# A change to a kernel

A Trainium2 kernel in Tile for eight cores. Each change is traced through the code before it is run; then its result is given, and at the end why.

## The inputs

From the reference program:

~~~python
kernel_name = 'mk_adj_preln_d1_adj_r2_febfc6'
_drawn_inputs = setup_float32
def setup_float32(seed: int=0):
    np.random.seed(seed)
    _w = jnp.asarray
    def _rec_inputs():
        import jax
        import jax.numpy as jnp
        _gk = jax.random.key(0)
        x = -0.0005207 + 1.001 * jax.random.normal(jax.random.fold_in(_gk, 1), (4096, 128), jnp.float32)
        _w = (1.0 + jnp.arange(4096, dtype=jnp.float32)) ** (-0.5)
        _w = _w / _w.mean()
        _pij = jnp.clip(0.000976562 * _w[:, None] * _w[None, :], 0.0, 1.0)
        _a = jax.random.uniform(jax.random.fold_in(_gk, 2), (4096, 4096)) < _pij
        _a = jnp.logical_or(_a, jnp.eye(4096, dtype=bool))
        _af = _a.astype(jnp.float32)
        adj = _af
        return (x, adj)
    x, adj = _rec_inputs()
    def _L0_gnn_setup():
        import jax, jax.numpy as jnp
        import numpy as np
        EPS = 1e-08
        NEG = -10000000000.0
        def _l2norm(v):
            n = jnp.sqrt(jnp.sum(v * v, axis=-1, keepdims=True))
            return v / jnp.maximum(n, EPS)
        key = jax.random.key(0)
        k1, k2, k3 = jax.random.split(key, 3)
        N, M, D = (4096, 4096, 128)
        x = jax.random.normal(k1, (N, D), dtype=jnp.float32)
        y = jax.random.normal(k2, (M, D), dtype=jnp.float32)
        adj = (jax.random.uniform(k3, (N, M)) < 0.02).astype(jnp.float32)
        adj = adj.at[jnp.arange(N), jnp.arange(N) % M].set(1.0)
        return {'x': x, 'y': y, 'adj': adj}
    _L0_gnn_all = _L0_gnn_setup()
    _L0_gnn_in = {k: v for k, v in _L0_gnn_all.items() if k in ('y',)}
    del _L0_gnn_all
    return {'x': x, 'adj': adj, 'L0_gnn_y': _L0_gnn_in['y']}
def setup_float32(seed=0):
    import zlib
    import numpy as np
    out = dict(_drawn_inputs(seed))
    spreads = {}
    factors = {}
    for name, (base, spread) in spreads.items():
        noise = np.random.default_rng([zlib.crc32(name.encode()), seed]).standard_normal(out[name].shape)
        drawn = base * np.exp(spread * noise) if base else spread * noise
        out[name] = jnp.asarray(drawn.astype(out[name].dtype))
    for name, factor in factors.items():
        out[name] = (out[name] * factor).astype(out[name].dtype)
    return out
def setup_inputs():
    return {k: jnp.asarray(v).astype(jnp.bfloat16) for k, v in setup_float32(0).items()}
~~~

## The kernel

This version passes the check below.

~~~python
from concourse import mybir
from concourse.masks import make_identity
from concourse.kernels.custom_comms.mesh import tile_mesh_allgather_device
BF = mybir.dt.bfloat16
F32 = mybir.dt.float32
ALU = mybir.AluOpType
ACTF = mybir.ActivationFunctionType
N, D, R = 4096, 128, 8
Q = N // R
J = Q // 128
T = N // 128
NY = 4
TY = T // NY
NA = 8
TA = T // NA
def input_shard_spec():
    return {
        "x": (("core_a", "core_b", "hbm"), None),
        "adj": (("core_a", "core_b", "hbm"), None),
    }
def kernel(tc, ins, outs):
    nc = tc.nc
    with (
        tc.sbuf_pool(name="const", bufs=1) as cp,
        tc.sbuf_pool(name="work", bufs=10) as wp,
        tc.psum_pool(name="ps_acc", bufs=1) as pacc,
        tc.psum_pool(name="ps_s", bufs=3) as pss,
        tc.psum_pool(name="ps_m", bufs=2) as psm,
    ):
        with tc.manual_schedule():
            body(tc, nc, ins["x"], ins["adj"], ins["L0_gnn_y"], outs[0], cp, wp, pacc, pss, psm)
def body(tc, nc, x, adj, y, out, cp, wp, pacc, pss, psm):
    x_sb = cp.tile([128, J, D], BF, name="x_sb")
    kT = [cp.tile([128, 1, TY * 128], BF, name=f"kT{c}") for c in range(NY)]
    adjT = [cp.tile([128, TA, Q], BF, name=f"adjT{c}") for c in range(NA)]
    yb = [cp.tile([128, TY, D + 1], BF, name=f"yb{c}") for c in range(NY)]
    nc.sync.dma_start(out=x_sb[:], in_=x[:, :].rearrange("(p j) d -> p j d", j=J))
    def load_y(c):
        nc.sync.dma_start_transpose(out=kT[c][:], in_=y[c * TY * 128:(c + 1) * TY * 128, :])
    def load_adj(c):
        nc.sync.dma_start_transpose(out=adjT[c][:], in_=adj[:, c * TA * 128:(c + 1) * TA * 128])
    load_y(0)
    load_y(1)
    load_adj(0)
    load_adj(1)
    load_y(2)
    load_adj(2)
    load_adj(3)
    load_y(3)
    for a in range(4, NA):
        load_adj(a)
    nc.scalar.preload_act_table_set("natural_log_exp_and_others")
    zeros = cp.tile([128, Q], BF, name="zeros")
    nc.vector.memset(zeros[:], 0.0)
    ident = cp.tile([128, 128], BF, name="ident")
    make_identity(nc, ident[:])
    ones = cp.tile([128, 1], BF, name="ones")
    nc.gpsimd.memset(ones[:], 1.0)
    mean_w = cp.tile([128, 128], F32, name="mean_w")
    nc.gpsimd.memset(mean_w[:], 0.5 / N)
    half = cp.tile([128, TY], F32, name="half")
    nc.gpsimd.memset(half[:], -0.5)
    for c in range(NY):
        nc.gpsimd.memset(yb[c][:, :, D:D + 1], 1.0)
    st = cp.tile([128, J, 6], F32, name="st")
    mv = cp.tile([128, J, 2], F32, name="mv")
    veps = cp.tile([128, J], F32, name="veps")
    vs = cp.tile([128, J], F32, name="vs")
    ss = cp.tile([128, J], F32, name="ss")
    lnq = cp.tile([128, J], F32, name="lnq")
    rq = cp.tile([128, J], F32, name="rq")
    cc = cp.tile([128, J, D], BF, name="cc")
    cs = cp.tile([128, J, D], BF, name="cs")
    qn = cp.tile([128, J, D], BF, name="qn")
    qT = cp.tile([128, 128, J], BF, name="qT")
    sq = [cp.tile([128, TY * 128], BF, name=f"sq{c}") for c in range(NY)]
    ssk = pacc.tile([128, T], F32, name="ssk")
    ssm = cp.tile([128, T], F32, name="ssm")
    lnk = cp.tile([128, TY], F32, name="lnk")
    rk = cp.tile([128, T], F32, name="rk")
    accA = pacc.tile([128, 2, D + 1], F32, name="accA")
    accB = pacc.tile([128, 2, D + 1], F32, name="accB")
    acc = [accA[:, 0], accA[:, 1], accB[:, 0], accB[:, 1]]
    yps = {}
    def warm(n):
        w = pss.tile([128, Q], F32, name="s_ps", tag="s")
        for _ in range(n):
            nc.tensor.matmul(w[:], zeros[:, 0:128], zeros[:], start=True, stop=True)
    def square(c, eng, lo=0, hi=TY):
        s = slice(lo * 128, hi * 128)
        eng.tensor_mul(sq[c][:, s], kT[c][:, 0, s], kT[c][:, 0, s])
    def key_sums(c, lo=0, hi=TY):
        for u in range(lo, hi):
            t = c * TY + u
            nc.tensor.matmul(ssk[:, t:t + 1], sq[c][:, u * 128:(u + 1) * 128], ones[:], start=True, stop=True)
        s = slice(c * TY + lo, c * TY + hi)
        nc.vector.tensor_scalar_max(ssm[:, s], ssk[:, s], 1e-16)
        return s
    def key_norms(c, lo=0, hi=TY):
        s = key_sums(c, lo, hi)
        nc.gpsimd.tensor_tensor(rk[:, s], ssm[:, s], half[:, 0:hi - lo], ALU.pow)
    def y_transpose(c, lo=0, hi=TY):
        if lo == 0:
            yps[c] = psm.tile([128, TY, 128], BF, name="yps", tag="m")
        for u in range(lo, hi):
            nc.tensor.transpose(yps[c][:, u, :], kT[c][:, 0, u * 128:(u + 1) * 128], ident[:])
    warm(8)
    for j in range(J):
        nc.vector.bn_stats(st[:, j, :], x_sb[:, j, :])
    for j in range(J):
        nc.vector.bn_aggr(mv[:, j, :], st[:, j, :])
    for j in range(J):
        nc.vector.tensor_scalar(cc[:, j, :], x_sb[:, j, :], mv[:, j, 0:1], 0.0, ALU.subtract, ALU.max)
        nc.scalar.activation(cs[:, j, :], cc[:, j, :], ACTF.Square, accum_out=ss[:, j:j + 1])
    nc.vector.tensor_scalar_add(veps[:], mv[:, :, 1], 1e-5)
    h0 = TY // 2
    square(0, nc.gpsimd, 0, h0)
    square(0, nc.vector, h0, TY)
    nc.vector.tensor_scalar_mul(vs[:], veps[:], 1e-16)
    nc.vector.tensor_max(ss[:], ss[:], vs[:])
    nc.scalar.activation(lnq[:], ss[:], ACTF.Ln, scale=65536.0)
    nc.scalar.activation(rq[:], lnq[:], ACTF.Exp, scale=-0.5)
    y_transpose(0)
    s0 = key_sums(0)
    nc.scalar.activation(lnk[:], ssm[:, s0], ACTF.Ln)
    nc.scalar.activation(rk[:, s0], lnk[:], ACTF.Exp, scale=-0.5)
    y_transpose(1)
    warm(2)
    square(1, nc.vector, 0, h0)
    qps = pss.tile([128, 2 * J, 128], BF, name="qps", tag="s")
    for j in range(J):
        if j < 3:
            nc.vector.tensor_scalar(qn[:, j, :], cc[:, j, :], rq[:, j:j + 1], 256.0, ALU.mult, ALU.mult)
        else:
            nc.scalar.activation(rq[:, j:j + 1], rq[:, j:j + 1], ACTF.Copy, scale=256.0)
            nc.scalar.activation(qn[:, j, :], cc[:, j, :], ACTF.Copy, scale=rq[:, j:j + 1])
    for j in range(J):
        nc.tensor.transpose(qps[:, j, :], qn[:, j, :], ident[:])
    qv = qT[:].rearrange("d p j -> d j p")
    nc.vector.tensor_copy(qv[:, :, 0:64], qps[:, 0:J, 0:64])
    nc.scalar.activation(qv[:, :, 64:128], qps[:, 0:J, 64:128], ACTF.Copy)
    warm(1)
    nc.vector.tensor_copy(yb[0][:, :, 0:D], yps.pop(0)[:])
    qTf = qT[:].rearrange("d p j -> d (p j)")
    es, ps_ = {}, {}
    def scores(t):
        s_ps = pss.tile([128, Q], F32, name="s_ps", tag="s")
        u = t % TY
        nc.tensor.matmul(s_ps[:], kT[t // TY][:, 0, u * 128:(u + 1) * 128], qTf, start=True, stop=True)
        e = wp.tile([128, Q], BF, name="e")
        nc.scalar.activation(e[:], s_ps[:], ACTF.Exp, scale=rk[:, t:t + 1])
        es[t] = e
    def mask(t):
        p = wp.tile([128, 128, J], BF, name="p")
        nc.vector.tensor_mul(p[:].rearrange("k p j -> k (p j)"), es.pop(t)[:], adjT[t // TA][:, t % TA, :])
        ps_[t] = p
    def pv(t, js=range(J)):
        p = ps_[t]
        for j in js:
            nc.tensor.matmul(acc[j], p[:, :, j], yb[t // TY][:, t % TY, :],
                             start=(t == 0 and j % 2 == 0), stop=(t == T - 1), skip_group_check=True)
    def y_evac(c):
        nc.vector.tensor_copy(yb[c][:, :, 0:D], yps.pop(c)[:])
    base = cp.tile([128, J, D], F32, name="base")
    rstd = cp.tile([128, J], F32, name="rstd")
    ysum = cp.tile([128, TA, D], F32, name="ysum")
    ymean = cp.tile([128, D], F32, name="ymean")
    def residual(j):
        nc.vector.scalar_tensor_tensor(base[:, j, :], cc[:, j, :], rstd[:, j:j + 1], x_sb[:, j, :], ALU.mult, ALU.add)
    def sum_y(c, i):
        v = yb[c][:, i * TA:(i + 1) * TA, 0:D]
        if c == 0 and i == 0:
            nc.gpsimd.tensor_copy(ysum[:], v)
        else:
            nc.gpsimd.tensor_add(ysum[:], ysum[:], v)
    def mean_y():
        nc.gpsimd.tensor_add(ysum[:, 0:2], ysum[:, 0:2], ysum[:, 2:4])
        nc.gpsimd.tensor_add(ysum[:, 0], ysum[:, 0], ysum[:, 1])
        ymb = psm.tile([128, D], F32, name="ymb", tag="m")
        nc.tensor.matmul(ymb[:], mean_w[:], ysum[:, 0], start=True, stop=True)
        nc.vector.tensor_copy(ymean[:], ymb[:])
    square_at = {5: 2, 16: 3}
    norms_at = {6: 2, 17: 3}
    yt_at = {7: (2, 0, 4), 8: (2, 4, 8), 18: (3, 0, 4), 19: (3, 4, 8)}
    evac_at = {2: 1, 10: 2, 21: 3}
    sum_at = {1: (0, 0), 2: (0, 1), 4: (1, 0), 7: (1, 1), 10: (2, 0), 11: (2, 1), 21: (3, 0), 22: (3, 1)}
    square(1, nc.vector, h0, TY)
    scores(0)
    scores(1)
    key_norms(1)
    nc.gpsimd.tensor_tensor(rstd[:], veps[:], half[:, 0:J], ALU.pow)
    nc.gpsimd.tensor_scalar_mul(rstd[:], rstd[:], 0.5)
    TAIL = 3
    for t in range(T):
        if t + 2 < T:
            scores(t + 2)
        if t in square_at:
            square(square_at[t], nc.vector)
        if t in norms_at:
            key_norms(norms_at[t])
        mask(t)
        if t in evac_at:
            y_evac(evac_at[t])
        if t in yt_at:
            y_transpose(*yt_at[t])
        if 0 < t <= T - TAIL:
            pv(t - 1)
        if t in sum_at:
            sum_y(*sum_at[t])
        if 12 <= t < 12 + J:
            residual(t - 12)
        if t == 26:
            mean_y()
    for js in ((0, 1), (2, 3)):
        for t in range(T - TAIL, T):
            pv(t, js)
    mine = cp.tile([128, J * D], BF, name="mine")
    every = cp.tile([128, R, J * D], BF, name="every")
    z = cp.tile([128, J], F32, name="z")
    r = cp.tile([128, J], F32, name="r")
    base2 = cp.tile([128, J, D], F32, name="base2")
    for i, a in enumerate((accA, accB)):
        s = slice(2 * i, 2 * i + 2)
        nc.vector.tensor_scalar(r[:, s], a[:, :, D], 1e-6, 2.0, ALU.max, ALU.mult)
        nc.vector.tensor_scalar(z[:, s], a[:, :, D], 1e-6, None, ALU.is_lt)
        nc.vector.reciprocal(r[:, s], r[:, s])
        for j in (2 * i, 2 * i + 1):
            nc.vector.scalar_tensor_tensor(base2[:, j, :], ymean[:], z[:, j:j + 1], base[:, j, :], ALU.mult, ALU.add)
        for j in (2 * i, 2 * i + 1):
            nc.vector.scalar_tensor_tensor(mine[:, j * D:(j + 1) * D], acc[j][:, 0:D], r[:, j:j + 1], base2[:, j, :], ALU.mult, ALU.add)
    tile_mesh_allgather_device(tc, every[:], mine[:], "R p f -> S p R f", replica_groups=[list(range(8))])
    nc.sync.dma_start(out=out[:, :].rearrange("(r p j) d -> p r (j d)", p=128, j=J), in_=every[:])
~~~

## The check

Each version is built for the chip and then run in the instruction-level simulator with its race detector on. The run must end, and the outputs must be finite and agree with the reference within bounds. A version can fail by a data race, a semaphore race, a deadlock, NaN or inf, wrong values, a read of memory that it has not written, or a refusal by the build. The simulator fills memory that was never written with NaN and refuses most reads of bytes that still belong to an earlier tile. Tile gives a tile its slot at its first write; tiles of one tag take their slots in the order in which the code first writes them, while other ready work may be reordered; a deadlock over slots is found when the kernel is built. The race detector takes semaphore waits and drains, with what follows from them, as order. Queue order serves between TensorE's matmuls and transposes, except in the row-tile case below; on another engine it does not order a compute instruction's write after an earlier compute instruction's read, whatever the distance. It also counts as data races, when nothing orders them, two engines on one PSUM bank and 32-partition quadrant, reads included; two matmuls from different row tiles of one tiling mode into one bank and quadrant; and two Pool instructions in which different Q7 cores both read or both write the same 16 partitions, the cores being counted from each operand's start partition. A wait on an engine's compute instruction covers its earlier compute instructions. Most reads of SBUF or PSUM bytes last written under another tensor's name are refused, padding included.

## Change 1, to the kernel above

~~~diff
--- before.py
+++ after.py
@@ -1,3 +1,4 @@
+import math
 from concourse import mybir
 from concourse.masks import make_identity
 from concourse.kernels.custom_comms.mesh import tile_mesh_allgather_device
@@ -13,6 +14,8 @@
 TY = T // NY
 NA = 8
 TA = T // NA
+LAG = [4, 3, 2, 1]
+TINY = 2.0 ** -60
 def input_shard_spec():
     return {
         "x": (("core_a", "core_b", "hbm"), None),
@@ -39,15 +42,9 @@
         nc.sync.dma_start_transpose(out=kT[c][:], in_=y[c * TY * 128:(c + 1) * TY * 128, :])
     def load_adj(c):
         nc.sync.dma_start_transpose(out=adjT[c][:], in_=adj[:, c * TA * 128:(c + 1) * TA * 128])
-    load_y(0)
-    load_y(1)
-    load_adj(0)
-    load_adj(1)
-    load_y(2)
-    load_adj(2)
-    load_adj(3)
-    load_y(3)
-    for a in range(4, NA):
+    for c in range(NY):
+        load_y(c)
+    for a in range(NA):
         load_adj(a)
     nc.scalar.preload_act_table_set("natural_log_exp_and_others")
     zeros = cp.tile([128, Q], BF, name="zeros")
@@ -57,11 +54,15 @@
     ones = cp.tile([128, 1], BF, name="ones")
     nc.gpsimd.memset(ones[:], 1.0)
     mean_w = cp.tile([128, 128], F32, name="mean_w")
-    nc.gpsimd.memset(mean_w[:], 0.5 / N)
+    nc.gpsimd.memset(mean_w[:], TINY / N)
+    fall = cp.tile([128, D + 1], BF, name="fall")
+    nc.gpsimd.memset(fall[:, D:D + 1], 2.0 * TINY)
+    ln256 = cp.tile([128, 1], F32, name="ln256")
+    nc.gpsimd.memset(ln256[:], 8 * math.log(2.0))
     half = cp.tile([128, TY], F32, name="half")
     nc.gpsimd.memset(half[:], -0.5)
     for c in range(NY):
-        nc.gpsimd.memset(yb[c][:, :, D:D + 1], 1.0)
+        nc.gpsimd.memset(yb[c][:, :, D:D + 1], 2.0)
     st = cp.tile([128, J, 6], F32, name="st")
     mv = cp.tile([128, J, 2], F32, name="mv")
     veps = cp.tile([128, J], F32, name="veps")
@@ -111,36 +112,34 @@
         nc.vector.bn_aggr(mv[:, j, :], st[:, j, :])
     for j in range(J):
         nc.vector.tensor_scalar(cc[:, j, :], x_sb[:, j, :], mv[:, j, 0:1], 0.0, ALU.subtract, ALU.max)
-        nc.scalar.activation(cs[:, j, :], cc[:, j, :], ACTF.Square, accum_out=ss[:, j:j + 1])
+        if j < 3:
+            nc.scalar.activation(cs[:, j, :], cc[:, j, :], ACTF.Square, accum_out=ss[:, j:j + 1])
     nc.vector.tensor_scalar_add(veps[:], mv[:, :, 1], 1e-5)
+    nc.vector.scalar_tensor_tensor(cs[:, 3, :], cc[:, 3, :], 1.0, cc[:, 3, :], ALU.mult, ALU.mult, accum_out=ss[:, 3:4])
+    nc.vector.tensor_scalar_mul(vs[:], veps[:], 1e-16)
     h0 = TY // 2
     square(0, nc.gpsimd, 0, h0)
-    square(0, nc.vector, h0, TY)
-    nc.vector.tensor_scalar_mul(vs[:], veps[:], 1e-16)
     nc.vector.tensor_max(ss[:], ss[:], vs[:])
     nc.scalar.activation(lnq[:], ss[:], ACTF.Ln, scale=65536.0)
-    nc.scalar.activation(rq[:], lnq[:], ACTF.Exp, scale=-0.5)
+    nc.scalar.activation(rq[:], lnq[:], ACTF.Exp, scale=-0.5, bias=ln256[:])
+    square(0, nc.vector, h0, TY)
     y_transpose(0)
-    s0 = key_sums(0)
-    nc.scalar.activation(lnk[:], ssm[:, s0], ACTF.Ln)
-    nc.scalar.activation(rk[:, s0], lnk[:], ACTF.Exp, scale=-0.5)
+    key_sums(0, 0, h0)
     y_transpose(1)
     warm(2)
-    square(1, nc.vector, 0, h0)
     qps = pss.tile([128, 2 * J, 128], BF, name="qps", tag="s")
-    for j in range(J):
-        if j < 3:
-            nc.vector.tensor_scalar(qn[:, j, :], cc[:, j, :], rq[:, j:j + 1], 256.0, ALU.mult, ALU.mult)
-        else:
-            nc.scalar.activation(rq[:, j:j + 1], rq[:, j:j + 1], ACTF.Copy, scale=256.0)
-            nc.scalar.activation(qn[:, j, :], cc[:, j, :], ACTF.Copy, scale=rq[:, j:j + 1])
+    nc.scalar.activation(qn[:, 3, :], cc[:, 3, :], ACTF.Copy, scale=rq[:, 3:4])
+    for j in range(3):
+        nc.vector.tensor_scalar(qn[:, j, :], cc[:, j, :], rq[:, j:j + 1], None, ALU.mult)
+    key_sums(0, h0, TY)
     for j in range(J):
         nc.tensor.transpose(qps[:, j, :], qn[:, j, :], ident[:])
-    qv = qT[:].rearrange("d p j -> d j p")
-    nc.vector.tensor_copy(qv[:, :, 0:64], qps[:, 0:J, 0:64])
-    nc.scalar.activation(qv[:, :, 64:128], qps[:, 0:J, 64:128], ACTF.Copy)
+    nc.scalar.activation(lnk[:], ssm[:, 0:TY], ACTF.Ln)
+    nc.scalar.activation(rk[:, 0:TY], lnk[:], ACTF.Exp, scale=-0.5)
+    hp = 64
+    nc.vector.tensor_copy(qT[:, 0:hp, :], qps[:, 0:J, 0:hp].rearrange("d j p -> d p j"))
+    nc.scalar.activation(qT[:, hp:128, :], qps[:, 0:J, hp:128].rearrange("d j p -> d p j"), ACTF.Copy)
     warm(1)
-    nc.vector.tensor_copy(yb[0][:, :, 0:D], yps.pop(0)[:])
     qTf = qT[:].rearrange("d p j -> d (p j)")
     es, ps_ = {}, {}
     def scores(t):
@@ -164,7 +163,8 @@
     base = cp.tile([128, J, D], F32, name="base")
     rstd = cp.tile([128, J], F32, name="rstd")
     ysum = cp.tile([128, TA, D], F32, name="ysum")
-    ymean = cp.tile([128, D], F32, name="ymean")
+    z = cp.tile([128, J], F32, name="z")
+    zd = cp.tile([128, J, 128], BF, name="zd")
     def residual(j):
         nc.vector.scalar_tensor_tensor(base[:, j, :], cc[:, j, :], rstd[:, j:j + 1], x_sb[:, j, :], ALU.mult, ALU.add)
     def sum_y(c, i):
@@ -173,60 +173,66 @@
             nc.gpsimd.tensor_copy(ysum[:], v)
         else:
             nc.gpsimd.tensor_add(ysum[:], ysum[:], v)
+    def empty_rows():
+        for i, a in enumerate((accA, accB)):
+            nc.vector.tensor_scalar(z[:, 2 * i:2 * i + 2], a[:, :, D], 1e-6, None, ALU.is_lt)
     def mean_y():
         nc.gpsimd.tensor_add(ysum[:, 0:2], ysum[:, 0:2], ysum[:, 2:4])
         nc.gpsimd.tensor_add(ysum[:, 0], ysum[:, 0], ysum[:, 1])
         ymb = psm.tile([128, D], F32, name="ymb", tag="m")
         nc.tensor.matmul(ymb[:], mean_w[:], ysum[:, 0], start=True, stop=True)
-        nc.vector.tensor_copy(ymean[:], ymb[:])
-    square_at = {5: 2, 16: 3}
-    norms_at = {6: 2, 17: 3}
-    yt_at = {7: (2, 0, 4), 8: (2, 4, 8), 18: (3, 0, 4), 19: (3, 4, 8)}
-    evac_at = {2: 1, 10: 2, 21: 3}
-    sum_at = {1: (0, 0), 2: (0, 1), 4: (1, 0), 7: (1, 1), 10: (2, 0), 11: (2, 1), 21: (3, 0), 22: (3, 1)}
-    square(1, nc.vector, h0, TY)
+        nc.vector.tensor_copy(fall[:, 0:D], ymb[:])
+    def add_fallback():
+        for j in range(J):
+            nc.tensor.matmul(acc[j], zd[:, j, :], fall[:], start=False, stop=False, skip_group_check=True)
     scores(0)
     scores(1)
+    square(1, nc.vector)
+    scores(2)
     key_norms(1)
+    y_evac(0)
+    y_transpose(2)
+    square(2, nc.vector)
+    y_evac(1)
+    key_norms(2)
+    y_transpose(3)
+    square(3, nc.vector)
+    y_evac(2)
+    key_norms(3)
     nc.gpsimd.tensor_tensor(rstd[:], veps[:], half[:, 0:J], ALU.pow)
     nc.gpsimd.tensor_scalar_mul(rstd[:], rstd[:], 0.5)
+    for c in range(NY):
+        for i in range(TY // TA):
+            sum_y(c, i)
+    done = 0
     TAIL = 3
     for t in range(T):
-        if t + 2 < T:
-            scores(t + 2)
-        if t in square_at:
-            square(square_at[t], nc.vector)
-        if t in norms_at:
-            key_norms(norms_at[t])
+        if t + 3 < T:
+            scores(t + 3)
         mask(t)
-        if t in evac_at:
-            y_evac(evac_at[t])
-        if t in yt_at:
-            y_transpose(*yt_at[t])
-        if 0 < t <= T - TAIL:
-            pv(t - 1)
-        if t in sum_at:
-            sum_y(*sum_at[t])
+        if t == 2:
+            y_evac(3)
+        while done < min(t - LAG[t // 8] + 1, T - TAIL):
+            pv(done)
+            done += 1
+            if done == 16:
+                empty_rows()
         if 12 <= t < 12 + J:
             residual(t - 12)
-        if t == 26:
+        if 20 <= t < 20 + J:
+            nc.vector.tensor_scalar_mul(zd[:, t - 20, :], ident[:], z[:, t - 20:t - 19])
+        if t == 27:
             mean_y()
+        if t == 29:
+            add_fallback()
+    for t in range(done, T - TAIL):
+        pv(t)
     for js in ((0, 1), (2, 3)):
         for t in range(T - TAIL, T):
             pv(t, js)
     mine = cp.tile([128, J * D], BF, name="mine")
     every = cp.tile([128, R, J * D], BF, name="every")
-    z = cp.tile([128, J], F32, name="z")
-    r = cp.tile([128, J], F32, name="r")
-    base2 = cp.tile([128, J, D], F32, name="base2")
-    for i, a in enumerate((accA, accB)):
-        s = slice(2 * i, 2 * i + 2)
-        nc.vector.tensor_scalar(r[:, s], a[:, :, D], 1e-6, 2.0, ALU.max, ALU.mult)
-        nc.vector.tensor_scalar(z[:, s], a[:, :, D], 1e-6, None, ALU.is_lt)
-        nc.vector.reciprocal(r[:, s], r[:, s])
-        for j in (2 * i, 2 * i + 1):
-            nc.vector.scalar_tensor_tensor(base2[:, j, :], ymean[:], z[:, j:j + 1], base[:, j, :], ALU.mult, ALU.add)
-        for j in (2 * i, 2 * i + 1):
-            nc.vector.scalar_tensor_tensor(mine[:, j * D:(j + 1) * D], acc[j][:, 0:D], r[:, j:j + 1], base2[:, j, :], ALU.mult, ALU.add)
+    for j in range(J):
+        nc.vector.scalar_tensor_tensor(mine[:, j * D:(j + 1) * D], acc[j][:, 0:D], acc[j][:, D:D + 1], base[:, j, :], ALU.divide, ALU.add)
     tile_mesh_allgather_device(tc, every[:], mine[:], "R p f -> S p R f", replica_groups=[list(range(8))])
     nc.sync.dma_start(out=out[:, :].rearrange("(r p j) d -> p r (j d)", p=128, j=J), in_=every[:])
~~~

### Trace

1. Hunks in order.
 - `import math`, `LAG`, `TINY`: constants only.
 - Load order: all four `load_y`, then all eight `load_adj`, all on `nc.sync`.
 - Constants: `mean_w` becomes `TINY / N`; new `fall` [128,129] BF with its column D set to 2·TINY; new `ln256` [128,1] F32; column D of `yb` becomes 2.0.
 - Query head: the Square of j = 3 moves to VectorE with `accum_out`; `rq` gets `bias=ln256[:]`; `key_sums(0)` is split at h0 = 4; the `qn` and `qT` copies are rewritten; the copy into `yb[0]` goes.
 - Names: `ymean` goes; `z` moves up; `zd` [128,4,128] BF is new.
 - Helpers: `empty_rows` reads `accA`/`accB`; `mean_y` writes `fall[:, 0:D]`; `add_fallback` does four matmuls into `acc`.
 - Before the loop: key preparation, transposes, evacuations and sums are hoisted; tag "m" and tag "s" are touched.
 - Loop: scores run three ahead, `pv` follows `LAG`, `y_evac(3)` sits at t = 2.
 - Tail: one `scalar_tensor_tensor` with divide per j; `r` and `base2` go.

2. Loads. The transposes stay on a single issuing engine, so no second descriptor stream is created. The Trainium skill's DMA page names a hazard for transposes on different streams; only SP issues them here. Each load has its own destination, and consumers wait on it through Tile. Closed.

3. Query scale. Is 256 applied once? Before, `rq` was exp(-0.5·ln(65536·ss)) = 1/(256·sqrt(ss)), and `qn` multiplied by 256. Now exp(-0.5·L + 8·ln 2) = 1/sqrt(ss), and `qn` multiplies by `rq` alone. `ln256` is written by the GpSimd memset before the activation, as a [128,1] F32 pointer operand. Equal values.

4. Sum for j = 3. `nc.vector.scalar_tensor_tensor(cs[:, 3, :], cc[:, 3, :], 1.0, cc[:, 3, :], ALU.mult, ALU.mult, accum_out=ss[:, 3:4])`. Both tensors are in SBUF and start at partition 0; the accumulator is F32. Whether the accumulation is an add is a property of the builder that the printed lines do not settle. If it is an add, `ss[:, 3]` equals the former Square sum. `ss[:, 0:3]` comes from ScalarE, and `tensor_max` follows both in code, so Tile has it wait. Small open risk.

5. Split key sums. `square(0, nc.gpsimd, 0, h0)` precedes `key_sums(0, 0, h0)`, which reads `sq0` blocks 0..3. `square(0, nc.vector, h0, TY)` precedes `key_sums(0, h0, TY)`. `ssk` is one bank: PE writes columns 4..7 while VectorE may still be reading 0..3? Both are accesses to one PSUM tensor by two engines, and Tile's bank tracking orders such a pair. `lnk` then reads `ssm[:, 0:TY]`, all eight columns written. Closed.

6. `qT` copy. Source `qps[:, 0:J, 0:64]` as d p j, destination `qT[:, 0:64, :]`; ScalarE takes 64..127. The index mapping equals the old `qv` form. Both read one bank, ordered by Tile as in step 5.

7. Tag "s", three slots: warm(8) takes 0, warm(2) 1, `qps` 2; warm(1), `scores(0)`, `scores(1)` and `scores(2)` then take slots that have come free. `scores(2)` needs only the warm tiles and `qps` to be finished, and their work stands before it in the code. At t = 0 `scores(3)` needs the Exp of tile 0, whose `rk` column is ready. At t = 28 `scores(31)` is the last. No cycle.

8. Tag "m", two slots: `yps0`, `yps1`, then `yps2` must wait for `y_evac(0)`. PE order: scores 0..2, key sums 1, transpose 2, key sums 2, transpose 3, key sums 3. VectorE order: square 1, max 1, evac 0, square 2, evac 1, max 2, square 3, evac 2, max 3. Transpose 2 waits for evac 0, which waits for max 1, which waits for key sums 1, earlier on PE. Transpose 3 waits for evac 1, which needs only transpose 1. `ymb` at t = 27 reuses a released slot. No deadlock.

9. Loop and `LAG`. t = 0..3: bound 0 or below, no `pv`. t = 4: bound 1, `pv(0)`. t = 7: `done` 4. t = 8: lag 3, bound 6, `pv(4)`, `pv(5)`. t = 15: `done` 13. t = 16: lag 2, `done` 15. t = 17: `done` 16, so `empty_rows` runs. t = 24: lag 1, `done` 24. t = 29: `done` 29 = T − TAIL. The later `range(done, T - TAIL)` is empty and the tail runs 29..31. At most four or five `p` tiles live among ten slots. Each `pv` occurs once.

10. `empty_rows` halfway. `z` marks rows empty over the first 16 key tiles only. Does a row that fills later get a wrong mean? Its fallback weight is 2·2^-60 against a real weight of order 1, so it vanishes in fp32. A truly empty row gives TINY·mean / (2·TINY) = mean/2, which agrees with the former 0.5/N mean. The PSUM page of the Trainium skill allows a synchronised read in the middle of a group. `zd` is filled at t = 20..23, after `z` at t = 17.

11. `add_fallback` at t = 29: `start=False` adds into columns whose bits `pv(0)` set; `zd` and `fall` are BF, and 2^-60 fits bf16. The final divide has one PSUM tensor input plus a PSUM pointer scalar; the skill's PSUM page says pointer scalars do not count against the one-PSUM-input limit. Denominator 2·sum gives the former factor 1/2. Closed.

12. Hoisted sums. Who writes `yb[c][:, :, 0:D]` before `sum_y` reads it? The sums are:
 `for c in range(NY): for i in range(TY // TA): sum_y(c, i)`, that is c = 0..3 and i = 0, 1, reading `yb[c][:, i * TA:(i + 1) * TA, 0:D]`.
 Evacuations placed before this in the code: `y_evac(0)`, `y_evac(1)`, `y_evac(2)`. `key_norms(3)` follows `y_evac(2)`, with no `y_evac(3)` after it. The only call for chunk 3 is inside the loop: `if t == 2: y_evac(3)`.

13. Could Tile still order that evacuation first? It derives RAW and WAR from the order in which instructions are traced. `sum_y(3, 0)` and `sum_y(3, 1)` are traced before the copy into `yb[3]`, so the copy becomes the later writer and waits for the reads. The sole earlier write of `yb[3]` is `nc.gpsimd.memset(yb[c][:, :, D:D + 1], 2.0)`, which touches column 128 only. Columns 0..127 of all eight blocks are unwritten when GpSimd adds them. The old table had evac 3 at t = 21 with the sums at t = 21 and 22 after it, so the order was kept there.

14. Consequence. `ysum` takes in bytes never written, NaN in the simulator; `mean_y` would carry them through `ymb` to `fall`, and 0·NaN in `add_fallback` would poison every `acc`. `pv` for tiles 24..31 is unaffected, as it comes after t = 2.

15. Forecast. The certain fault is the GpSimd read in `sum_y(3, 0)` of `yb[3][:, 0:4, 0:D]` ahead of `y_evac(3)`; it holds on every schedule. NaN in the output would be its downstream form, but the read comes first. The `accum_out` form in step 4 is only a possible fault. The version should fail as a read of unwritten memory.

Verdict before the run: it reads memory that it has not written, or goes out of bounds (chance of passing: 3 in 100).

### Result

The version read memory that it had not written, or went out of bounds.

~~~text
concourse.bass_interp.WorkerFailure: Worker process crashed during simulation: 1 (exit code 1), 2 (exit code 1), 3 (exit code 1), 4 (exit code 1), 5 (exit code 1), 6 (exit code 1), 7 (exit code 1), 8 (exit code 1)
Worker 1 raised RuntimeError: Attempt to read data for sbuf tensor yb3_127 (id: 22) accessed memory that's uninitialized
(The other workers' errors are in this exception's `raised`, and on stderr.)
~~~

## Trying a fix

Steps 12 and 13 found this fault: `yb3_127` in the message is likely `yb[3]`, which `sum_y(3, 0)` reads before `y_evac(3)`. A repair must put that copy ahead of the sums; moving it there keeps all the sums hoisted, and `pv` still follows it.

~~~diff
--- before.py
+++ after.py
@@ -200,4 +200,5 @@
     y_evac(2)
     key_norms(3)
+    y_evac(3)
     nc.gpsimd.tensor_tensor(rstd[:], veps[:], half[:, 0:J], ALU.pow)
     nc.gpsimd.tensor_scalar_mul(rstd[:], rstd[:], 0.5)
@@ -211,6 +212,4 @@
             scores(t + 3)
         mask(t)
-        if t == 2:
-            y_evac(3)
         while done < min(t - LAG[t // 8] + 1, T - TAIL):
             pv(done)
~~~

The copy writes columns 0..127 of `yb[3]` before both sums are traced, so each sum waits for it. It needs only `y_transpose(3)`, earlier on TensorE, which needs `y_evac(1)`, earlier on VectorE; tag "m" gains no cycle. Each chunk is evacuated once. What remains is a fault the first hid: the `accum_out` sum for j = 3, or the values of the fallback and divide. Both look right, so a pass is likely. Chance of passing: 91 in 100.

The patched version stopped with an error in the simulator.

~~~text
concourse.bass_interp.WorkerFailure: Worker process crashed during simulation: 1 (exit code 1), 2 (exit code 1), 3 (exit code 1), 4 (exit code 1), 5 (exit code 1), 6 (exit code 1), 7 (exit code 1), 8 (exit code 1)
Worker 1 raised NotImplementedError: DVE TensorScalarPtr wait:S[PE_88]>=238 out=[dt.bfloat16@mine_671_set:[[512, 128], [1, 128]]] in=[dt.float32@accA_182_set:[[258, 128], [1, 128]], dt.float32@accA_182_set+128:[[258, 128], [1, 1]], dt.float32@base_262_set:[[512, 128], [1, 128]]] op0=AluOpType.divide reverse0=False op1=AluOpType.add reverse1=False apply_transpose=False is_tensor_scalar_addr=False is_scalar_tensor_tensor=True is_tensor_tensor_scan=False negate_second_output=False  layer=timed_kernel: divide has no VectorE implementation on trn2 (neuron-cc rejects it); use GpSimd
(The other workers' errors are in this exception's `raised`, and on stderr.)
~~~

### A second try, on top of the first

The run shows that the first fault is gone: the simulation now reaches the tail, where a second fault, hidden by the first, shows. The message names a VectorE instruction that writes `mine_671_set`, reads `accA_182_set`, takes its scalar from `accA_182_set+128` and has `op0=AluOpType.divide`. Offset 128 is column D, so this is the last `scalar_tensor_tensor` for j = 0, whose `ALU.divide` change 1 brought in; VectorE has no divide on trn2. The same line serves j = 1 to 3, and no other printed line divides. GpSimd, which the message suggests, cannot read `accA` or `accB` in PSUM. A repair must supply the quotient on VectorE: `nc.vector.reciprocal` of column D into an SBUF tile, then `ALU.mult`, as the former tail did, without its `ALU.max`, factor 2 or `base2`.

~~~diff
--- before.py
+++ after.py
@@ -232,6 +232,9 @@
     mine = cp.tile([128, J * D], BF, name="mine")
     every = cp.tile([128, R, J * D], BF, name="every")
-    for j in range(J):
-        nc.vector.scalar_tensor_tensor(mine[:, j * D:(j + 1) * D], acc[j][:, 0:D], acc[j][:, D:D + 1], base[:, j, :], ALU.divide, ALU.add)
+    r = cp.tile([128, J], F32, name="r")
+    for i, a in enumerate((accA, accB)):
+        nc.vector.reciprocal(r[:, 2 * i:2 * i + 2], a[:, :, D])
+        for j in (2 * i, 2 * i + 1):
+            nc.vector.scalar_tensor_tensor(mine[:, j * D:(j + 1) * D], acc[j][:, 0:D], r[:, j:j + 1], base[:, j, :], ALU.mult, ALU.add)
     tile_mesh_allgather_device(tc, every[:], mine[:], "R p f -> S p R f", replica_groups=[list(range(8))])
     nc.sync.dma_start(out=out[:, :].rearrange("(r p j) d -> p r (j d)", p=128, j=J), in_=every[:])
~~~

Every operator in the tail now stood in the version that passed. Column D is positive: twice a weight sum, or 2^-59 from `fall` on an empty row, whose reciprocal 2^59 is finite in fp32 and times mean·2^-60 gives mean/2. Tile orders the reciprocal after the last `pv`. The new tile `r` takes 32 bytes per partition, padding included. New in it is a `reciprocal` that reads PSUM, which VectorE may do. Left are hidden races or wrong values, neither seen in the code. Chance of passing: 91 in 100.

The patched version passed the check.

The pass confirms both patches together: the copy into `yb[3]` before the sums, run alone, ended the unwritten read, and the reciprocal and multiply then passed. They cure both faults. Given up are the place of `y_evac(3)` behind `mask(2)` and the single divide per j. The first try's "Both look right" was false of the divide, which VectorE does not have. The second try's "must supply the quotient on VectorE" was too strict: `accA` and `accB` could also be copied to SBUF first and the quotient formed on GpSimd, with `ALU.pow` for the reciprocal and then a multiply. The patched version was not run on a chip.

## Why change 1 failed

The rule for the first fault is the check's: most reads of memory not written are refused, this GpSimd add's among them. Tile does not supply a missing write, since it takes dependencies from the order of the code. In the kernel above, chunk 0 was copied into `yb[0]` before the loop, the two tables kept the sums of chunks 1 to 3 in or after the iteration of their evacuation, and within one iteration `y_evac` stood before `sum_y`.

The second fault has its own rule, which the simulator states: divide has no VectorE implementation on trn2. Rules on PSUM operands do not decide that. Before the change the tail took a `reciprocal` and used `ALU.mult`, so no divide was asked of VectorE.

On a chip (not run) the add would take whatever bytes lay there into `ysum`, and through `fall` into `acc`. Rows with no neighbour would get a wrong mean, and NaN or inf bytes would spoil every row, because zero times NaN is NaN.

The trace in hindsight. Steps 12 and 13 decided it, by listing the evacuations written before the hoisted sums and finding none for chunk 3.

Step 9's counts hold on a recount: with lag 4 the bound at t = 3 is 3 − 4 + 1 = 0 and at t = 4 it is 1, and `done` is 13 at t = 15 and 15 at t = 16.

Step 4's accumulator doubt is settled for the simulator: the patched version keeps that line and passes. Step 11 closed the divide by PSUM rules alone, without asking whether VectorE has `ALU.divide`. The run of the first patch reached that line and stopped there, so "Closed" was wrong for it.

To carry over. When a change hoists a block of reads out of a loop, list for every index the write that feeds it and confirm that each stands earlier in the code; under Tile a write traced later waits for the read. Where a change brings in a new operator, check that the engine has it as well as that the operands are legal.
